# Neighbour-masked attention, then a top-two mixture-of-experts layer over 4096 tokens

A Trainium2 kernel in Tile, and a series of changes to it. Each change is traced through the code, then its result is given.

The shapes are N = 4096 tokens, D = 512 and E = 8 experts, so there are 32 query tiles and `DC` is 4; the first phase normalises and projects the tokens and lists the neighbour keys of each query tile. The second phase steps through `items`, one own-tile item and `listed[i]` listed items per query tile: `fetch` gathers keys, values and mask rows nine items ahead, TensorE multiplies, ScalarE takes the exponential and VectorE applies the mask. `later` finishes each query tile in six pieces and runs one routing job, if any is left, in each step that is not busy; the routed rows of a group sit in the two-slot tag `rows` and go to `xs_d` by scatters queued in `waiting`, while `W1` is loaded slice by slice. If a list was too short or a sum left its range, `redo` starts a dense fallback; the last phase then runs the experts over `xs_d`. The framework orders all conflicting accesses to tiles, except the pairs of writes to `xs_d` that `declare_no_dep` releases.

## The inputs

The reference program's inputs, by name, type and shape:

~~~text
x: float32 [4096, 512]
adj: float32 [4096, 4096]
L0_gnn_Wks: float32 [8, 512, 64]
L0_gnn_Wqs: float32 [8, 512, 64]
L0_gnn_Wvs: float32 [8, 512, 64]
L0_gnn_Wo: float32 [8, 64, 512]
L0_ffn_Wg: float32 [512, 8]
L0_ffn_bg: float32 [8]
L0_ffn_W1: float32 [8, 512, 512]
L0_ffn_b1: float32 [8, 512]
L0_ffn_W2: float32 [8, 512, 512]
L0_ffn_b2: float32 [8, 512]
~~~

## The kernel

This version passes the check below. Parts that the changes do not touch are left out, as marked.

~~~python
import math
from contextlib import ExitStack
import concourse.bass as bass
import concourse.tile as tile
from concourse import mybir
from concourse.bass import ts
from concourse.masks import make_identity
from concourse._compat import with_exitstack
F32 = mybir.dt.float32
BF16 = mybir.dt.bfloat16
I32 = mybir.dt.int32
AF = mybir.ActivationFunctionType
ALU = mybir.AluOpType
AX = mybir.AxisListType
PSUM = bass.MemoryType.PSUM
DRAM = bass.MemoryType.DRAM
P = 128
EPS = 1e-5
IDENTITY_BIAS = 0.01
MASK_VAL = 1e16
LISTED = [
    28, 20, 18, 16, 15, 14, 13, 13, 12, 12, 11, 11, 11, 10, 10, 10,
    10, 10, 9, 9, 9, 9, 9, 9, 9, 8, 8, 8, 8, 8, 8, 8,
]
@with_exitstack
def kernel_body(
# ... lines 27 to 36 left out
    bg: bass.AP,
    W1: bass.AP,
    b1: bass.AP,
    W2: bass.AP,
    b2: bass.AP,
    out: bass.AP,
):
    nc = tc.nc
    N, D = x.shape
    H, KD = Wo.shape[0], Wo.shape[1]
    E, _, HID = W1.shape
    DC = D // P
    HC = HID // P
    NT = N // P
    TB = 512
    NTB = N // TB
    TPB = TB // P
    NP = H * KD // P
    KV = 2 * H * KD
    SP, PE = mybir.EngineType.SP, mybir.EngineType.PE
    DIAG = math.exp(IDENTITY_BIAS)
    LOW, HIGH = 1e-25, 1e37
    R = N + P
    NB = (2 * N + E * (P - 1)) // P
    W = D + 4
    listed = [min(n, NT) for n in LISTED]
    at = [sum(listed[:i]) for i in range(NT + 1)]
    const = ctx.enter_context(tc.tile_pool(name="const", bufs=1))
    dram = ctx.enter_context(tc.tile_pool(name="dram", bufs=1, space=DRAM))
    qT_d = dram.tile([P, NP, N], F32, name="qT_d")
    kT_d = dram.tile([P, NP, N], F32, name="kT_d")
    kv_d = dram.tile([N + 1, KV], F32, name="kv_d")
    xs_d = dram.tile([E * R + P, W], F32, name="xs_d")
    adjT_rows = adjT.rearrange("i k q -> (i k) q")
    ident = const.tile([P, P], F32, name="ident")
    make_identity(nc, ident)
    ones = const.tile([P, P], BF16, name="ones")
    nc.vector.memset(ones, 1.0)
    below = const.tile([P, P], BF16, name="below")
# ... lines 76 to 79 left out
    number = const.tile([P, 1], F32, name="number")
    nc.gpsimd.iota(number, pattern=[[0, 1]], base=0, channel_multiplier=1,
                   allow_small_or_imprecise_dtypes=True)
    key_of = const.tile([P, at[NT]], I32, name="key_of")
    mask_of = const.tile([P, at[NT]], I32, name="mask_of")
    longer = const.tile([P, NT], F32, name="longer")
    fine = const.tile([P, NT, 2], F32, name="fine")
    wo = const.tile([P, NP, D], F32, name="wo")
    Q4 = P // 4
    wg = const.tile([P, DC, Q4], F32, name="wg")
    nc.vector.memset(wg, 0.0)
    bg_sb = const.tile([P, E], F32, name="bg_sb")
    gather4 = const.tile([P, E], F32, name="gather4")
# ... lines 93 to 95 left out
    start_e = const.tile([P, E], F32, name="start_e")
    nc.gpsimd.iota(start_e, pattern=[[R, E]], base=0, channel_multiplier=0,
                   allow_small_or_imprecise_dtypes=True)
    before = const.tile([P, E, E], F32, name="before")
    nc.vector.memset(before, 0.0)
    for e in range(1, E):
        nc.vector.memset(before[:, e, :e], 1.0)
    kth = const.tile([P, 2, E], F32, name="kth")
    nc.vector.memset(kth[:, 0], 0.0)
    nc.vector.memset(kth[:, 1], 1.0)
    ids = const.tile([P, NT], F32, name="ids")
    nc.gpsimd.iota(ids, pattern=[[P, NT]], base=0, channel_multiplier=1,
                   allow_small_or_imprecise_dtypes=True)
    count = const.tile([P, E], BF16, name="count")
    nc.vector.memset(count, 0.0)
    nth = const.tile([P, NB], F32, name="nth")
    nc.gpsimd.iota(nth, pattern=[[1, NB]], base=0, channel_multiplier=0,
                   allow_small_or_imprecise_dtypes=True)
    full = const.tile([P, NT], F32, name="full")
    nc.gpsimd.iota(full, pattern=[[P, NT]], base=0, channel_multiplier=0,
                   allow_small_or_imprecise_dtypes=True)
    first = const.tile([P, NB], F32, name="first")
    table = const.tile([1, 2 * NB + E], I32, name="table")
    redo = const.tile([1, 1], I32, name="redo")
    def mean_var(pool, mv, xin, name):
        stats = pool.tile([P, nc.vector.BN_STATS_DIM], F32, tag="stats", name=f"stats_{name}")
        nc.vector.bn_stats(stats, xin)
        nc.vector.bn_aggr(mv[:, :2], stats)
    def inverse_root(mv):
        m, v, r, t = (mv[:, :, j] for j in range(4))
        nc.vector.tensor_scalar_add(v, v, EPS)
        nc.vector.tensor_scalar(
            r.bitcast(I32), v.bitcast(I32), -0.5, float(0x5F3759DF), op0=ALU.mult, op1=ALU.add
        )
        for _ in range(3):
            nc.vector.scalar_tensor_tensor(t, r, -0.5, r, op0=ALU.mult, op1=ALU.mult)
            nc.vector.tensor_mul(t, t, v)
            nc.vector.scalar_tensor_tensor(r, t, 1.5, r, op0=ALU.add, op1=ALU.mult)
        nc.vector.scalar_tensor_tensor(t, m, -1.0, r, op0=ALU.mult, op1=ALU.mult)
    def normalize(dst, xin, mv):
        nc.scalar.activation(dst, xin, AF.Identity, bias=mv[:, 3:4], scale=mv[:, 2:3])
    def transposed(psum, dst, src, name, tag="pt"):
        pt = psum.tile([P, DC, P], F32, tag=tag, name=f"pt_{name}")
        for c in range(DC):
            nc.tensor.transpose(pt[:, c, :], src[:, ts(c, P)], ident)
        nc.scalar.copy(dst, pt)
    C = N // P
    G = 4
    NX = C + 3
    CHUNK = 14
    with tc.tile_pool(name="adjT", bufs=3) as ap, tc.tile_pool(
        name="wqkv", bufs=1
    ) as wp, tc.tile_pool(name="p1", bufs=3) as work, tc.tile_pool(
        name="p1b", bufs=2
    ) as block, tc.tile_pool(name="lists", bufs=2) as lp, tc.tile_pool(
        name="ps1t", bufs=2, space=PSUM
    ) as ps_t, tc.tile_pool(name="ps1", bufs=3, space=PSUM) as ps, tc.tile_pool(
        name="ps1a", bufs=1, space=PSUM
    ) as ps_a, tc.tile_pool(
        name="ps1l", bufs=2, space=PSUM
    ) as ps_l, tc.manual_schedule():
        w = {n: wp.tile([P, DC, H * KD], F32, name=f"w{n}") for n in "kvq"}
        xts = {}
        def load_x(i):
            xts[i] = work.tile([P, D], F32, tag="xt", bufs=6, name=f"xt_{i}")
            nc.sync.dma_start(out=xts[i], in_=x[ts(i, P), :])
# ... lines 162 to 171 left out
        one_f = lp.tile([P, NT], F32, bufs=1, name="one_f")
        nc.vector.memset(one_f, 1.0)
        step = lp.tile([P, P], BF16, bufs=1, name="step")
# ... lines 175 to 178 left out
        other = lp.tile([P, NT], F32, bufs=1, name="other")
        part = lp.tile([P, NT], F32, bufs=1, name="part")
# ... lines 181 to 188 left out
        slots = lp.tile([P, max(listed) * P], F32, bufs=1, name="slots")
        nc.gpsimd.iota(slots, pattern=[[1, max(listed) * P]], base=0, channel_multiplier=0,
                       allow_small_or_imprecise_dtypes=True)
        slot_of = lp.tile([P, NT], F32, bufs=1, name="slot_of")
        nc.gpsimd.iota(slot_of, pattern=[[P, NT]], base=P, channel_multiplier=1,
                       allow_small_or_imprecise_dtypes=True)
        room = lp.tile([P, NT], F32, bufs=1, name="room")
        for i in range(NT):
            nc.gpsimd.memset(room[:, i : i + 1], float(listed[i] * P))
        again_c = lp.tile([P, G, C], F32, bufs=1, name="again_c")
        zero = lp.tile([1, KV], F32, bufs=1, name="zero")
        def list_constants():
            nc.vector.tensor_sub(step, ident, step)
            nc.vector.tensor_mul(other, other, part)
            nc.vector.tensor_scalar(other, other, -1.0, 1.0, op0=ALU.mult, op1=ALU.add)
            nc.vector.memset(again_c, 1.0)
            nc.vector.memset(again_c[:, :, 0:1], 0.0)
            nc.vector.memset(zero, 0.0)
            nc.sync.dma_start(out=kv_d[N : N + 1, :], in_=zero)
        adj_in, flags, base, row_x, started, rows_of = {}, {}, {}, {}, {}, {}
        def load_adj(i):
            adj_in[i] = ap.tile([P, C, P], F32, tag="a", name=f"adjT_{i}")
            nc.sync.dma_start(out=adj_in[i], in_=adjT[i, :N].rearrange("(p c) q -> p c q", c=C))
        def neighbours(i):
            g, j = divmod(i, G)
            if j == 0:
                flags[g] = lp.tile([P, G, C], F32, tag="flags", name=f"flags_{g}")
            nc.vector.tensor_reduce(flags[g][:, j, :], adj_in.pop(i), axis=AX.X, op=ALU.max)
        def count_1(g):
# ... lines 218 to 221 left out
            upto = lp.tile([P, G, C], F32, tag="upto", name=f"upto_{g}")
# ... lines 223 to 226 left out
            x_g = lp.tile([P, G, NX], BF16, tag="x", name=f"x_{g}")
            nc.vector.tensor_copy(x_g[:, :, :C], upto)
            row_x[g] = x_g
        def count_2(g):
            x_g = row_x[g]
            pb = ps_a.tile([P, 2, G], F32, tag="a", name=f"pb_{g}")
            nc.tensor.matmul(pb[:, 0], below, x_g[:, :, C - 1], start=True, stop=True)
            nc.tensor.matmul(pb[:, 1], ones, x_g[:, :, C - 1], start=True, stop=True)
            base[g] = pb
        def count_3(g):
            x_g, pb = row_x[g], base[g]
            b = lp.tile([P, G], F32, tag="base", name=f"base_{g}")
            nc.vector.tensor_copy(b, pb[:, 0])
            nc.vector.tensor_tensor(longer[:, ts(g, G)], pb[:, 1], room[:, ts(g, G)], op=ALU.is_gt)
            most = lp.tile([P, G, NT], F32, tag="most", name=f"most_{g}")
# ... lines 242 to 245 left out
            hi = lp.tile([P, G], F32, tag="hi", name=f"hi_{g}")
            nc.vector.tensor_reduce(hi, most, axis=AX.X, op=ALU.add)
            lo = lp.tile([P, G], F32, tag="lo", name=f"lo_{g}")
# ... lines 249 to 253 left out
        def steps(g):
            pd = ps_a.tile([P, G, NX], F32, tag="a", name=f"pd_{g}")
            nc.tensor.matmul(pd, step, row_x[g], start=True, stop=True)
            x_g = lp.tile([P, G, NX], BF16, tag="dx", name=f"dx_{g}")
            nc.scalar.copy(x_g, pd)
            row_x[g] = x_g
        def begun(i):
            g, j = divmod(i, G)
            n = listed[i] * P
            started[i] = lp.tile([P, n], BF16, tag="started", name=f"started_{i}")
            nc.gpsimd.tensor_scalar(
                started[i], slots[:, :n], base[g][:, j : j + 1], None, op0=ALU.is_ge
            )
        def chunks(i):
            return [(t0, min(CHUNK, listed[i] - t0)) for t0 in range(0, listed[i], CHUNK)]
        def list_rows(i, k):
            g, j = divmod(i, G)
            t0, m = chunks(i)[k]
            pr = ps_l.tile([P, CHUNK, NX], F32, tag="l", name=f"pr_{i}_{t0}")
            for t in range(m):
                nc.tensor.matmul(
                    pr[:, t, :], started[i][:, ts(t0 + t, P)], row_x[g][:, j, :],
                    start=True, stop=True,
                )
            rows_of[i, k] = pr
        def list_keys(i, k):
            t0, m = chunks(i)[k]
            pr = rows_of.pop((i, k))
            within = lp.tile([P, m], F32, tag="within", name=f"within_{i}_{t0}")
# ... lines 283 to 287 left out
            past = lp.tile([P, m, C], F32, tag="past", name=f"past_{i}_{t0}")
# ... lines 289 to 292 left out
            key = lp.tile([P, m], F32, tag="key", name=f"key_{i}_{t0}")
# ... lines 294 to 301 left out
        def tokens_1(i):
            b, t = divmod(i, TPB)
            if t == 0:
                mvs[b] = block.tile([P, TPB, 4], F32, tag="mv", name=f"mv_{b}")
            mean_var(work, mvs[b][:, t], xts[i], f"a{i}")
            if b == 0 and t == 0:
                inverse_root(mvs[b][:, :1])
            elif t == TPB - 1:
                inverse_root(mvs[b][:, int(b == 0) :])
        def tokens_2(i):
            b, t = divmod(i, TPB)
            xns[i] = work.tile([P, D], F32, tag="xn", name=f"xn_{i}")
            normalize(xns[i], xts.pop(i), mvs[b][:, t])
        def tokens_3(i):
            b, t = divmod(i, TPB)
            if t == 0:
                xTs[b] = block.tile([P, DC, TB], F32, tag="xT", name=f"xT_{b}")
            transposed(ps_t, xTs[b][:, :, ts(t, P)], xns.pop(i), f"a{i}")
        def lists_at(g, s):
            def rows(i):
                for k in range(len(chunks(i))):
                    list_rows(i, k)
                    if k:
                        list_keys(i, k - 1)
            def keys(i):
                list_keys(i, len(chunks(i)) - 1)
# ... lines 328 to 353 left out
        def project_kv(b, t):
            i = b * TPB + t
            row = work.tile([P, 2, H * KD], F32, tag="kv", name=f"kv_{i}")
            for s, n in enumerate("kv"):
                pv = ps.tile([P, H * KD], F32, tag="mm", name=f"p{n}_{i}")
                for c in range(DC):
                    nc.tensor.matmul(
                        pv, xTs[b][:, c, ts(t, P)], w[n][:, c, :],
                        start=(c == 0), stop=(c == DC - 1),
                    )
                nc.scalar.copy(row[:, s], pv)
            nc.sync.dma_start(out=kv_d[ts(i, P), :], in_=row.rearrange("p s d -> p (s d)"))
        def project_q(b, p, qT):
            pq = ps.tile([P, TB], F32, tag="mm", name=f"pq_{b}_{p}")
            for c in range(DC):
                nc.tensor.matmul(
                    pq, w["q"][:, c, ts(p, P)], xTs[b][:, c, :],
                    start=(c == 0), stop=(c == DC - 1),
                )
            nc.scalar.mul(qT[:, p, :], pq, KD ** -0.5)
# ... lines 374 to 386 left out
        for u in range(8 * NTB + 1):
# ... lines 388 to 395 left out
            if b < NTB:
# ... lines 397 to 405 left out
                else:
                    if s == 4:
                        qT = block.tile([P, NP, TB], F32, tag="qT", name=f"qT_{b}")
# ... lines 409 to 415 left out
            for f in due:
                f()
    def gate_0(pt, row):
        for c in range(DC):
            nc.tensor.transpose(pt[:, c, :], row[:, ts(c, P)], ident)
    def gate_1(i, xT, psum, tag):
        pg = psum.tile([P, P], F32, tag=tag, name=f"pg_{i}")
        for c in range(DC):
            nc.tensor.matmul(
                pg[c * Q4 : (c + 1) * Q4], wg[:, c, :], xT[:, c, :], start=True, stop=True,
                tile_position=(0, c * Q4),
            )
        return pg
    def gate_2(i, pg, pool):
        l4 = pool.tile([P, P], F32, tag="l4", name=f"l4_{i}")
        nc.scalar.copy(l4, pg)
        return l4
    def gate_3(i, l4, psum, tag):
        pl = psum.tile([P, E], F32, tag=tag, name=f"pl_{i}")
        nc.tensor.matmul(pl, l4, gather4, start=True, stop=True)
        return pl
    def route_1(m, l, pool, name):
        own = l.unsqueeze(3).to_broadcast([P, m, E, E])
        other = l.unsqueeze(2).to_broadcast([P, m, E, E])
        ahead = pool.tile([P, m, E, E], F32, tag="ahead", name=f"ahead_{name}")
        nc.vector.tensor_tensor(ahead, other, own, op=ALU.is_gt)
        same = pool.tile([P, m, E, E], F32, tag="same", name=f"same_{name}")
# ... lines 443 to 445 left out
        rank = pool.tile([P, m, E], F32, tag="rank", name=f"rank_{name}")
        nc.vector.tensor_reduce(rank, ahead, axis=AX.X, op=ALU.add)
        chosen = pool.tile([P, m, E], BF16, tag="chosen", name=f"chosen_{name}")
        nc.vector.tensor_single_scalar(chosen, rank, 2.0, op=ALU.is_lt)
        counts = pool.tile([P, m, E], BF16, tag="counts", name=f"counts_{name}")
        nc.vector.tensor_copy(counts, count.unsqueeze(1).to_broadcast([P, m, E]))
        if m > 1:
            more = pool.tile([P, E], F32, tag="chosen_m", name=f"chosen_m_{name}")
# ... lines 454 to 460 left out
    def route_2(m, chosen, counts, psum, tag, name):
        pp = psum.tile([P, m, E], F32, tag=tag, name=f"pp_{name}")
        nc.tensor.matmul(pp, below, chosen, start=True, stop=False)
        for j in range(m - 1):
            nc.tensor.matmul(
                pp[:, j + 1 :], ones,
                chosen[:, j].unsqueeze(1).to_broadcast([P, m - 1 - j, E]),
                start=False, stop=False,
            )
        nc.tensor.matmul(pp, ones, counts, start=False, stop=True)
        return pp
    def route_3(m, l, rank, pp, rows, pool, name):
        place = pool.tile([P, m, E], F32, tag="place", name=f"place_{name}")
        nc.vector.tensor_add(place, pp, start_e.unsqueeze(1).to_broadcast([P, m, E]))
        is_k = pool.tile([P, m, 2, E], F32, tag="is_k", name=f"is_k_{name}")
        nc.vector.tensor_tensor(
            is_k, rank.unsqueeze(2).to_broadcast([P, m, 2, E]),
            kth.unsqueeze(1).to_broadcast([P, m, 2, E]), op=ALU.is_equal,
        )
        part = pool.tile([P, m, 2, E], F32, tag="part", name=f"part_{name}")
        top = pool.tile([P, m, 2], F32, tag="top", name=f"top_{name}")
        nc.vector.tensor_mul(part, is_k, l.unsqueeze(2).to_broadcast([P, m, 2, E]))
        nc.vector.tensor_reduce(top, part, axis=AX.X, op=ALU.add)
        slot = pool.tile([P, m, 2], F32, tag="slot", name=f"slot_{name}")
        nc.vector.tensor_mul(is_k, is_k, place.unsqueeze(2).to_broadcast([P, m, 2, E]))
        nc.vector.tensor_reduce(slot, is_k, axis=AX.X, op=ALU.add)
        slot_i = pool.tile([P, m, 2], I32, tag="slot_i", name=f"slot_i_{name}")
        nc.vector.tensor_copy(slot_i, slot)
        less = pool.tile([P, m], F32, tag="less", name=f"less_{name}")
        nc.vector.tensor_sub(less, top[:, :, 1], top[:, :, 0])
        nc.scalar.activation(less, less, AF.Exp)
        more = pool.tile([P, m], F32, tag="more", name=f"more_{name}")
        nc.vector.tensor_scalar_add(more, less, 1.0)
        nc.vector.reciprocal(more, more)
        nc.vector.tensor_mul(rows[:, :, D + 1], less, more)
        nc.vector.tensor_sub(rows[:, :, D + 2], more, rows[:, :, D + 1])
        nc.vector.tensor_copy(rows[:, :, D + 3], slot[:, :, 0])
        return slot_i
    scatters = []
    def route_4(rows, slot_i, j, k, at_once=False):
        s = nc.gpsimd.indirect_dma_start(
            out=xs_d, out_offset=bass.IndirectOffsetOnAxis(ap=slot_i[:, j, k : k + 1], axis=0),
            in_=rows[:, j, :], in_offset=None,
        )
        for t in scatters[: len(scatters) - at_once]:
            tc.declare_no_dep(s.ins, t.ins, reason="other rows")
        scatters.append(s)
    why = "computed from counts that sum to 2 N"
    def finish_routing(pool, psum, blank):
        pn = psum.tile([P, E], F32, name="pn")
        nc.tensor.matmul(pn, ones, count, start=True, stop=True)
        many = pool.tile([P, E], F32, name="many")
        nc.vector.tensor_copy(many, pn)
        more = pool.tile([P, E, NT], F32, name="more")
# ... lines 515 to 518 left out
        tiles_e = pool.tile([P, E], F32, name="tiles_e")
        nc.vector.tensor_reduce(tiles_e, more, axis=AX.X, op=ALU.add)
        none = pool.tile([P, E], F32, name="none")
        nc.vector.memset(none, 0.0)
        upto = pool.tile([P, E], F32, name="upto_e")
# ... lines 524 to 526 left out
        past = pool.tile([P, NB, E], F32, name="past_e")
# ... lines 528 to 531 left out
        expert = pool.tile([P, NB], F32, name="expert")
# ... lines 533 to 546 left out
        nc.vector.tensor_add(first, first, number.to_broadcast([P, NB]))
        nc.sync.dma_start(out=xs_d[E * R : E * R + P, :], in_=blank)
        for e in range(E):
            last = nc.values_load(
                table[:, 2 * NB + e : 2 * NB + e + 1], engines=(SP,), min_val=e * R,
                max_val=e * R + N, skip_runtime_bounds_check_because=why,
            )
            s = nc.sync.dma_start(out=xs_d[bass.ds(last, P), :], in_=blank)
            for t in scatters:
                tc.declare_no_dep(s.ins, t.ins, reason="other rows")
            scatters.append(s)
    w1_cm = tc.tile_pool(name="w1", bufs=1)
    w1p = w1_cm.__enter__()
    w1 = w1p.tile([P, E, DC, HID], F32, name="w1")
    blank = w1p.tile([P, W], F32, name="blank")
    nc.vector.memset(blank, 0.0)
    nc.gpsimd.iota(blank[:, D : D + 1].bitcast(I32), pattern=[[0, 1]], base=N,
                   channel_multiplier=1)
    nc.sync.dma_start(out=out[N : N + P, :], in_=blank[:, :D])
    AHEAD = 9
    GROUPS = [4] * (NT // 4 - 1) + [2, 1, 1]
    with tc.tile_pool(name="kv", bufs=AHEAD + 1) as kvp, tc.tile_pool(
        name="p2", bufs=4
    ) as work, tc.tile_pool(name="p2a", bufs=2) as two, tc.tile_pool(
        name="p2o", bufs=1
    ) as single, tc.tile_pool(name="p3", bufs=2) as small, tc.tile_pool(
        name="ps_s", bufs=3, space=PSUM
    ) as ps_s, tc.tile_pool(name="ps_o", bufs=1, space=PSUM) as ps_o, tc.tile_pool(
        name="ps_k", bufs=1, space=PSUM
    ) as ps_k, tc.tile_pool(name="ps_e", bufs=2, space=PSUM) as ps_e:
        order = tc.manual_schedule()
        order.__enter__()
        ones32 = single.tile([P, Q4], F32, name="ones32")
        nc.vector.memset(ones32, 1.0)
        eye_d = single.tile([P, P], F32, name="eye_d")
        nc.vector.tensor_scalar_mul(eye_d, ident, DIAG)
        half_q = single.tile([P, 2, Q4], F32, name="half_q")
        nc.vector.memset(half_q, 0.0)
        spread = single.tile([P, NP, P], F32, name="spread")
# ... lines 586 to 588 left out
        for p in range(NP):
            u, j = divmod(p, 2)
            for r in range(2):
                row = (2 * u + r) * Q4 + j * Q4 // 2
                nc.vector.tensor_copy(
                    spread[:, p, r * KD : (r + 1) * KD],
                    ident[:, row : row + 1].to_broadcast([P, KD]),
                )
        q_in, x_in, kv, mask, kT, es, po, acc = {}, {}, {}, {}, {}, {}, {}, {}
        items = [(i, c) for i in range(NT) for c in range(-1, listed[i])]
        group_of, groups = {}, []
        for m in GROUPS:
            i0 = sum(GROUPS[: len(groups)])
            groups.append((i0, m))
            for i in range(i0, i0 + m):
                group_of[i] = len(groups) - 1
        def load_q(i):
            q_in[i] = two.tile([P, NP, P], F32, tag="q", name=f"q_{i}")
            nc.sync.dma_start(out=q_in[i], in_=qT_d[:, :, ts(i, P)])
        def load_x(i):
            x_in[i] = two.tile([P, D], F32, tag="xt", name=f"xr_{i}")
            nc.sync.dma_start(out=x_in[i], in_=x[ts(i, P), :])
        def fetch(n):
            i, c = items[n]
            kv[n] = kvp.tile([P, KV], F32, tag="kv", name=f"kv_{i}_{c}")
            mask[n] = kvp.tile([P, P], F32, tag="mask", name=f"mask_{i}_{c}")
            if c < 0:
                nc.sync.dma_start(out=kv[n], in_=kv_d[ts(i, P), :])
                nc.sync.dma_start(out=mask[n], in_=adjT[i, ts(i, P), :])
                return
            s = slice(at[i] + c, at[i] + c + 1)
            for to, src, of in ((kv[n], kv_d, key_of), (mask[n], adjT_rows, mask_of)):
                nc.gpsimd.indirect_dma_start(
                    out=to, out_offset=None, in_=src,
                    in_offset=bass.IndirectOffsetOnAxis(ap=of[:, s], axis=0),
                )
            if waiting and n % 3 == 0:
                waiting.pop(0)[1]()
        waiting = []
        def turn(n):
            kT[n] = work.tile([P, NP, P], F32, tag="kT", bufs=3, name=f"kT_{n}")
            pk = ps_k.tile([P, 2, TB], F32, tag="k", name=f"pk_{n}")
            for p in range(NP):
                for r in range(2):
                    half = slice(r * KD, (r + 1) * KD)
                    nc.tensor.transpose(
                        pk[:, r, ts(p, KD)], kv[n][half, ts(p, P)], ident[half, half]
                    )
            nc.scalar.copy(
                kT[n].rearrange("k p (r j) -> k r p j", r=2),
                pk[:, :, : NP * KD].rearrange("k r (p j) -> k r p j", p=NP),
            )
        def scores(n):
            i, c = items[n]
            s = [ps_s.tile([P, NP, P], F32, tag="s", name=f"s{r}_{i}_{c}") for r in range(2)]
            k = kT.pop(n)
            for p in range(NP):
                for r in range(2):
                    rows = slice(r * KD, (r + 1) * KD)
                    nc.tensor.matmul(
                        s[r][:, p, :], k[rows, p, :], q_in[i][rows, p, :],
                        start=True, stop=True,
                    )
            if c < 0:
                e = two.tile([P, 2 * NP, P], F32, tag="acc", name=f"acc_{i}")
                acc[i] = e
            else:
                e = work.tile([P, 2 * NP, P], F32, tag="e", name=f"e_{i}_{c}")
            for r in range(2):
                nc.scalar.activation(e[:, r * NP : (r + 1) * NP], s[r], AF.Exp)
            es[n] = e
        def masked(n):
            e, m = es[n], mask.pop(n)
            if items[n][1] < 0:
                nc.vector.tensor_max(m, m, eye_d)
            nc.vector.tensor_mul(e, e, m.unsqueeze(1).to_broadcast([P, 2 * NP, P]))
        def values(n):
            i, c = items[n]
            e = es.pop(n)
            if c < 0:
                po[i] = ps_o.tile([P, NP, P], F32, tag="o", name=f"po_{i}")
            v = kv.pop(n)[:, H * KD :]
            for p in range(NP):
                for r in range(2):
                    h = 2 * p + r
                    nc.tensor.matmul(
                        po[i][r * KD : (r + 1) * KD, p, :], v[:, ts(h, KD)], e[:, r * NP + p, :],
                        start=(c < 0 and p == 0), stop=(c == listed[i] - 1),
                        skip_group_check=True,
                    )
            if c >= 0:
                nc.vector.tensor_add(acc[i], acc[i], e)
        osb, sums, rinv, rb, py, mv, row, lg, x2T, l4 = ({} for _ in range(10))
        ranks, slots_i = {}, {}
        LAST = 6
        jobs = []
        first_of_step = []
        def piece(i, k):
# ... lines 687 to 689 left out
            if k == 1:
                sums[i] = ps_e.tile([P, P], F32, tag="e", name=f"sums_{i}")
                a = acc.pop(i)
                for t in range(2):
                    for q in range(4):
                        u, r = divmod(q, 2)
                        nc.tensor.matmul(
                            sums[i][q * Q4 : (q + 1) * Q4], half_q[:, t],
                            a[:, r * NP + 2 * u + t, :], start=(t == 0), stop=(t == 1),
                            tile_position=(0, q * Q4), skip_group_check=True,
                        )
            if k == 2:
                rinv[i] = single.tile([P, P], F32, tag="rinv", name=f"rinv_{i}")
                nc.vector.reciprocal(rinv[i], sums[i])
                test = single.tile([P, P], F32, tag="test", name=f"test_{i}")
                nc.scalar.activation(test, sums.pop(i), AF.Copy, accum_out=fine[:, i, 0:1])
                load_x(i)
            if k == 3:
                rb[i] = ps_e.tile([P, NP, P], F32, tag="e", name=f"rb_{i}")
                for p in range(NP):
                    nc.tensor.matmul(rb[i][:, p], spread[:, p], rinv[i], start=True, stop=True)
                test = single.tile([P, P], F32, tag="test", name=f"test2_{i}")
                nc.scalar.activation(test, rinv.pop(i), AF.Copy, accum_out=fine[:, i, 1:2])
            if k == 4:
                nc.vector.tensor_mul(osb[i], osb[i], rb.pop(i))
            if k == 5:
                py[i] = ps_e.tile([P, D], F32, tag="e", name=f"py_{i}")
                o = osb.pop(i)
                for p in range(NP):
                    nc.tensor.matmul(
                        py[i], o[:, p, :], wo[:, p, :], start=(p == 0), stop=(p == NP - 1)
                    )
            if k == 6:
                if j == 0:
                    while waiting and waiting[0][0] < g - 1:
                        waiting.pop(0)[1](True)
                    row[g] = small.tile([P, m, W], F32, tag="rows", name=f"rows_{g}")
                    lg[g] = small.tile([P, m, E], F32, tag="l", name=f"l_{g}")
                    mv[g] = small.tile([P, m, 4], F32, tag="mv", name=f"mv_{g}")
                    nc.vector.tensor_copy(
                        row[g][:, :, D].bitcast(I32), ids[:, i0 : i0 + m]
                    )
                y = row[g][:, j, :D] if m > 1 else x_in[i]
                nc.vector.tensor_add(y, x_in[i], py.pop(i))
                nc.sync.dma_start(out=out[ts(i, P), :], in_=y)
                mean_var(small, mv[g][:, j], y, f"b{i}")
                if j == m - 1:
                    jobs.extend(route(g))
                if m > 1:
                    x_in.pop(i)
        def route(g):
            i0, m = groups[g]
            def norm(j):
                y = row[g][:, j, :D]
                normalize(y, y if m > 1 else x_in.pop(i0), mv[g][:, j])
            def start():
                inverse_root(mv[g])
                return lambda: norm(0)
            def turn_x(j):
                pt = ps_e.tile([P, DC, P], F32, tag="e", name=f"pt_b{i0 + j}")
                gate_0(pt, row[g][:, j, :D])
                def then():
                    x2T[j] = single.tile([P, DC, P], F32, tag="x2T", name=f"x2T_{i0 + j}")
                    nc.scalar.copy(x2T[j], pt)
                return then
            def product(j):
                pg = gate_1(i0 + j, x2T.pop(j), ps_e, "e")
                def then():
                    l4[j] = gate_2(i0 + j, pg, single)
                return then
            def logits(j):
                pl = gate_3(i0 + j, l4.pop(j), ps_e, "e")
                def then():
                    nc.vector.tensor_add(lg[g][:, j], pl, bg_sb)
                    if j + 1 < m:
                        norm(j + 1)
                return then
            def rank():
                ranks[g] = route_1(m, lg[g], small, f"{g}")
            def place():
                r, chosen, counts = ranks.pop(g)
                pp = route_2(m, chosen, counts, ps_e, "e", f"{g}")
                def then():
                    slots_i[g] = route_3(m, lg.pop(g), r, pp, row[g], small, f"{g}")
                    for t in range(m):
                        for s in range(2):
                            waiting.append((g, lambda at_once=False, t=t, s=s: route_4(
                                row[g], slots_i[g], t, s, at_once)))
                return then
            todo = [start]
            for j in range(m):
                todo += [lambda j=j: turn_x(j), lambda j=j: product(j), lambda j=j: logits(j)]
            return todo + [rank, place]
        left = []
        def begin():
            while first_of_step:
                first_of_step.pop(0)()
        def later(n):
            busy = False
            for n0, i in left:
                piece(i, n - n0)
                busy = busy or n - n0 in (1, 3, 5)
            if jobs and not busy:
                then = jobs.pop(0)()
                if then:
                    first_of_step.append(then)
        load_q(0)
        for n in range(AHEAD):
# ... lines 798 to 803 left out
        loads = [(e, c) for e in range(E) for c in range(DC)]
        for n, (i, c) in enumerate(items):
            begin()
            if n + AHEAD < len(items):
                fetch(n + AHEAD)
            if c == 2 and i + 1 < NT:
                load_q(i + 1)
            if n >= 60 and n % 8 == 0 and loads:
                e, d = loads.pop(0)
                nc.sync.dma_start(out=w1[:, e, d], in_=W1[e, ts(d, P), :])
            if c < 0 and i:
                osb[i - 1] = single.tile([P, NP, P], F32, tag="o", bufs=2, name=f"o_{i - 1}")
                nc.scalar.copy(osb[i - 1], po.pop(i - 1))
            if n + 3 < len(items):
                turn(n + 3)
            if n + 2 < len(items):
                scores(n + 2)
            values(n)
            later(n)
            if n + 2 < len(items):
                masked(n + 2)
            if c == listed[i] - 1:
                left.append((n, i))
        order.__exit__(None, None, None)
        osb[NT - 1] = single.tile([P, NP, P], F32, tag="o", bufs=2, name=f"o_{NT - 1}")
        nc.scalar.copy(osb[NT - 1], po.pop(NT - 1))
        n = len(items)
        while n <= len(items) + LAST or jobs or first_of_step:
            begin()
            later(n)
            while waiting:
                waiting.pop(0)[1]()
            n += 1
        bad = small.tile([P, NT, 3], F32, name="bad")
# ... lines 838 to 840 left out
        least = small.tile([P, 1], F32, name="least")
        nc.vector.tensor_reduce(least, bad, axis=AX.XY, op=ALU.min)
        nc.vector.tensor_single_scalar(least, least, 0.5, op=ALU.is_lt)
        pf = ps_e.tile([P, 1], F32, tag="e", name="pf")
        nc.tensor.matmul(pf[:1], least, ones32[:, :1], start=True, stop=True)
        nc.vector.tensor_copy(redo, pf[:1])
    w2_cm = tc.tile_pool(name="w2", bufs=1)
    w2p = w2_cm.__enter__()
    w2 = w2p.tile([P, E, HC, D], F32, name="w2")
    for e in range(E):
        nc.scalar.dma_start(out=w2[:, e], in_=W2[e].rearrange("(c p) f -> p c f", p=P))
    with tc.tile_pool(name="end", bufs=1) as pool, tc.tile_pool(
# ... lines 853 to 858 left out
    with tc.If(again > 0):
        with tc.tile_pool(name="g0", bufs=1) as one, tc.tile_pool(
            name="g0t", bufs=1, space=PSUM
        ) as ps_t, tc.For_i(0, N, P) as t0:
            k = one.tile([P, D], F32, name="gkr")
            nc.sync.dma_start(out=k, in_=kv_d[bass.ds(t0, P), : H * KD])
            kt = one.tile([P, NP, P], F32, name="gkT")
            transposed(ps_t, kt, k, "gk")
            nc.sync.dma_start(out=kT_d[:, :, bass.ds(t0, P)], in_=kt)
        v_d = kv_d[:N, H * KD :].rearrange("(c p) d -> p c d", p=P)
        with tc.tile_pool(name="g1", bufs=1) as one, tc.tile_pool(
            name="g2", bufs=2
        ) as work, tc.tile_pool(name="gs", bufs=2, space=PSUM) as ps_s, tc.tile_pool(
            name="gt", bufs=2, space=PSUM
        ) as ps_t, tc.tile_pool(name="go", bufs=1, space=PSUM) as ps_o, tc.tile_pool(
            name="ge", bufs=1, space=PSUM
        ) as ps_e, tc.For_i(0, N, P) as t0:
            q = one.tile([P, NP, P], F32, name="gq")
            nc.sync.dma_start(out=q, in_=qT_d[:, :, bass.ds(t0, P)])
            xt = one.tile([P, D], F32, name="gx")
            nc.sync.dma_start(out=xt, in_=x[bass.ds(t0, P), :])
            po = ps_o.tile([P, H, KD], F32, name="gpo")
            rinv = one.tile([P, H], F32, name="grinv")
            for h in range(H):
                pr, r0 = divmod(h * KD, P)
                s = one.tile([P, N], F32, tag="gs", name=f"gs_{h}")
                nc.sync.dma_start(out=s, in_=adj[bass.ds(t0, P), :])
                d = s[:, bass.ds(t0, P)]
                nc.vector.tensor_max(d, d, ident)
# ... lines 888 to 892 left out
                for j in range(N // TB):
                    k = work.tile([P, TB], F32, tag="gk", name=f"gk_{h}_{j}")
                    nc.sync.dma_start(out=k, in_=kT_d[:, pr, ts(j, TB)])
                    pss = ps_s.tile([P, TB], F32, tag="s", name=f"gps_{h}_{j}")
                    nc.tensor.matmul(
                        pss, q[r0 : r0 + KD, pr, :], k[r0 : r0 + KD, :],
                        start=True, stop=True,
                    )
                    new = work.tile([P, 1], F32, tag=f"top{j}", name=f"gtop_{h}_{j}")
                    nc.vector.tensor_tensor_reduce(
                        out=s[:, ts(j, TB)], in0=pss, in1=s[:, ts(j, TB)], scale=1.0,
                        scalar=-3.0e38 if top is None else top,
                        op0=ALU.add, op1=ALU.max, accum_out=new,
                    )
                    top = new
                neg = work.tile([P, 1], F32, tag="neg", name=f"gneg_{h}")
                nc.vector.tensor_scalar_mul(neg, top, -1.0)
                total = work.tile([P, 1], F32, tag="total", name=f"gtotal_{h}")
                nc.scalar.activation(s, s, AF.Exp, bias=neg, accum_out=total)
                nc.vector.reciprocal(rinv[:, h : h + 1], total)
                for g in range(NT // TPB):
                    vh = work.tile([P, TPB, KD], F32, tag="gv", name=f"gv_{h}_{g}")
                    nc.sync.dma_start(out=vh, in_=v_d[:, ts(g, TPB), ts(h, KD)])
                    pt = ps_t.tile([P, TPB, P], F32, tag="t", name=f"gpt_{h}_{g}")
                    for j in range(TPB):
                        nc.tensor.transpose(pt[:, j, :], s[:, ts(g * TPB + j, P)], ident)
                    sT = work.tile([P, TPB, P], F32, tag="sT", name=f"gsT_{h}_{g}")
                    nc.vector.tensor_copy(sT, pt)
# ... lines 921 to 926 left out
            o = one.tile([P, H, KD], F32, name="go")
            nc.vector.tensor_mul(o, po, rinv.unsqueeze(2).to_broadcast([P, H, KD]))
            oT = one.tile([P, NP, P], F32, name="goT")
            transposed(ps_e, oT, o.rearrange("p h k -> p (h k)"), "go")
            py = ps_e.tile([P, D], F32, tag="y", name="gpy")
# ... lines 932 to 939 left out
        with tc.tile_pool(name="g3", bufs=1) as one, tc.tile_pool(
            name="g3p", bufs=1, space=PSUM
        ) as psum:
            now = one.tile([P, 1], F32, name="gnow")
            nc.vector.tensor_copy(now, number)
            with tc.For_i(0, N, P) as t0:
                xt = one.tile([P, D], F32, name="gx2")
                nc.sync.dma_start(out=xt, in_=out[bass.ds(t0, P), :])
                rows = one.tile([P, 1, W], F32, name="grows")
                nc.vector.tensor_copy(rows[:, :, D].bitcast(I32), now)
                nc.vector.tensor_scalar_add(now, now, float(P))
                m = one.tile([P, 1, 4], F32, name="gmv")
# ... lines 952 to 954 left out
                xT = one.tile([P, DC, P], F32, name="gx2T")
                transposed(psum, xT, rows[:, 0, :D], "g", "a")
                lg4 = gate_2("g", gate_1("g", xT, psum, "b"), one)
                l = one.tile([P, 1, E], F32, name="gl")
# ... lines 959 to 966 left out
        with tc.tile_pool(name="g4", bufs=1) as pool, tc.tile_pool(
# ... lines 968 to 970 left out
    with tc.tile_pool(name="p4", bufs=2) as work, tc.tile_pool(
        name="ps_x", bufs=2, space=PSUM
    ) as ps_x, tc.tile_pool(name="ps_h", bufs=2, space=PSUM) as ps_h, tc.tile_pool(
        name="ps_t", bufs=2, space=PSUM
    ) as ps_t, tc.tile_pool(name="ps_y", bufs=2, space=PSUM) as ps_y:
        rows, es, xTs, bs, hs, hTs = {}, {}, {}, {}, {}, {}
        def fetch(b):
            e = nc.values_load(
                table[:, b : b + 1], engines=(SP, PE), min_val=0, max_val=E - 1,
                skip_runtime_bounds_check_because=why,
            )
            f = nc.values_load(
                table[:, NB + b : NB + b + 1], engines=(SP,), min_val=0, max_val=E * R,
                skip_runtime_bounds_check_because=why,
            )
            r = work.tile([P, W], F32, tag="row", bufs=5, name=f"r_{b}")
            nc.sync.dma_start(out=r, in_=xs_d[bass.ds(f, P), :])
            bb = work.tile([P, 2, D], F32, tag="bb", bufs=4, name=f"bb_{b}")
            nc.sync.dma_start(out=bb[:, 0], in_=b1[bass.ds(e, 1), :].partition_broadcast(P))
            nc.sync.dma_start(out=bb[:, 1], in_=b2[bass.ds(e, 1), :].partition_broadcast(P))
            rows[b], es[b], bs[b] = r, e, bb
        def turn(b):
            xT = work.tile([P, DC, P], F32, tag="xT", name=f"xT4_{b}")
            transposed(ps_x, xT, rows[b], f"e{b}")
            xTs[b] = xT
        def hidden(b):
            ph = ps_h.tile([P, HID], F32, tag="h", name=f"ph_{b}")
            for c in range(DC):
                nc.tensor.matmul(
                    ph, xTs[b][:, c, :], w1[:, bass.ds(es[b], 1), c, :],
                    start=(c == 0), stop=(c == DC - 1),
                )
            h = work.tile([P, HID], F32, tag="h", name=f"h_{b}")
            nc.vector.tensor_add(h, ph, bs[b][:, 0])
            nc.scalar.activation(h, h, AF.Gelu)
            hs[b] = h
        def turn_hidden(b):
            pt = ps_t.tile([P, HC, P], F32, tag="t", name=f"pht_{b}")
            for c in range(HC):
                nc.tensor.transpose(pt[:, c, :], hs[b][:, ts(c, P)], ident)
            hT = work.tile([P, HC, P], F32, tag="hT", name=f"hT_{b}")
            nc.vector.tensor_copy(hT, pt)
            hTs[b] = hT
        def second(b):
            r = rows[b]
            gate = work.tile([P, 2], F32, tag="gate", name=f"gate_{b}")
# ... lines 1017 to 1023 left out
            py = ps_y.tile([P, D], F32, tag="y", name=f"py_{b}")
# ... lines 1025 to 1029 left out
            y = work.tile([P, D], F32, tag="y", bufs=3, name=f"y_{b}")
# ... lines 1031 to 1055 left out
_INS = [
# ... lines 1057 to 1059 left out
SPARE = 128
_OUTS = [((4096 + SPARE, 512), "float32")]
def kernel(**inputs):
# ... lines 1063 to 1074 left out
    for name in _INS:
        a = _np.ascontiguousarray(inputs[name])
        arrays[f"in_{name}_dram"] = a
        args.append(
            nc.dram_tensor(
# ... lines 1080 to 1082 left out
    for i, (shape, dtype) in enumerate(_OUTS):
        dt = _mybir.dt.from_np(_np.dtype(dtype))
        args.append(nc.dram_tensor(f"out_{i}_dram", shape, dt, kind="ExternalOutput").ap())
# ... lines 1086 to 1090 left out
~~~

## The check

Each version is built for the chip and then run in the instruction-level simulator with its race detector on. The run must end, and the outputs must be finite and agree with the reference within bounds. A version can fail by a data race (a PSUM bank conflict among them), a semaphore race, a deadlock, NaN or inf, wrong values, a read of memory that it has not written, or a refusal by the build. The simulator fills memory that was never written with NaN and refuses most reads of bytes that still belong to an earlier tile. Tile gives a tile its slot at its first write; tiles of one tag take their slots in the order in which the code first writes them, while other ready work may be reordered; a deadlock over slots is found when the kernel is built.

## Change 1, to the kernel above

~~~diff
--- before.py
+++ after.py
@@ -18,10 +18,7 @@
 EPS = 1e-5
 IDENTITY_BIAS = 0.01
 MASK_VAL = 1e16
-LISTED = [
-    28, 20, 18, 16, 15, 14, 13, 13, 12, 12, 11, 11, 11, 10, 10, 10,
-    10, 10, 9, 9, 9, 9, 9, 9, 9, 8, 8, 8, 8, 8, 8, 8,
-]
+LISTED = [8]*32
 @with_exitstack
 def kernel_body(
     ctx: ExitStack,
@@ -808,7 +805,7 @@
                 fetch(n + AHEAD)
             if c == 2 and i + 1 < NT:
                 load_q(i + 1)
-            if n >= 60 and n % 8 == 0 and loads:
+            if n >= 56 and n % 7 == 0 and loads:
                 e, d = loads.pop(0)
                 nc.sync.dma_start(out=w1[:, e, d], in_=W1[e, ts(d, P), :])
             if c < 0 and i:
~~~

The change sets all 32 entries of `LISTED` to 8 and issues the `W1` loads every seventh item from item 56 instead of every eighth from item 60. Two things are to be checked: whether `loads` is empty before the loop over the shortened `items` ends, and whether every query tile whose neighbours exceed its `room` is marked in `longer` so that `redo` sends it to the fallback.

`listed` becomes 8 for each of the 32 tiles, and each tile has one own-tile item and eight listed ones, so `items` has 288 entries and n ends at 287. `loads` has E * DC = 32 pairs. The condition holds at 56, 63 and so on up to 287, from 7 * 8 to 7 * 41, which is 34 steps. The last pair leaves at n = 273, so every slice of `w1` has its load before `hidden`.

`room` is filled from the same list, with `float(listed[i] * P)` = 1024 per tile. `count_2` multiplies `ones` by `x_g[:, :, C - 1]`, whose entries count at most C = 32 keys and are exact in BF16. `count_3` compares that total with `room` by `ALU.is_gt` into `longer[:, ts(g, G)]`, and eight groups of four fill all 32 columns. The threshold follows the shortened lists, and the diff leaves the way from `longer` to `redo` alone. The fallback walks `For_i(0, N, P)` over dense `adj` rows, so a marked tile is recomputed whatever its list length. Fewer fetches pop scatters between groups, but the unchanged drain before `row[g]` still issues what is left of group `g - 2`.

Verdict: it passes the check.

Result: the version passed the check.

## Change 2, to the kernel above

~~~diff
--- before.py
+++ after.py
@@ -497,12 +497,12 @@
         nc.vector.tensor_copy(rows[:, :, D + 3], slot[:, :, 0])
         return slot_i
     scatters = []
-    def route_4(rows, slot_i, j, k, at_once=False):
+    def route_4(rows, slot_i, j, k):
         s = nc.gpsimd.indirect_dma_start(
             out=xs_d, out_offset=bass.IndirectOffsetOnAxis(ap=slot_i[:, j, k : k + 1], axis=0),
             in_=rows[:, j, :], in_offset=None,
         )
-        for t in scatters[: len(scatters) - at_once]:
+        for t in scatters:
             tc.declare_no_dep(s.ins, t.ins, reason="other rows")
         scatters.append(s)
     why = "computed from counts that sum to 2 N"
@@ -721,8 +721,6 @@
                     )
             if k == 6:
                 if j == 0:
-                    while waiting and waiting[0][0] < g - 1:
-                        waiting.pop(0)[1](True)
                     row[g] = small.tile([P, m, W], F32, tag="rows", name=f"rows_{g}")
                     lg[g] = small.tile([P, m, E], F32, tag="l", name=f"l_{g}")
                     mv[g] = small.tile([P, m, 4], F32, tag="mv", name=f"mv_{g}")
@@ -773,8 +771,7 @@
                     slots_i[g] = route_3(m, lg.pop(g), r, pp, row[g], small, f"{g}")
                     for t in range(m):
                         for s in range(2):
-                            waiting.append((g, lambda at_once=False, t=t, s=s: route_4(
-                                row[g], slots_i[g], t, s, at_once)))
+                            waiting.append((g, lambda t=t, s=s: route_4(row[g], slots_i[g], t, s)))
                 return then
             todo = [start]
             for j in range(m):
~~~

The change removes `at_once` from `route_4` and its callers, along with the loop that empties older groups from `waiting` before `row[g]` is allocated. Two things are to be checked: whether the pops in `fetch` issue all scatters of group `g - 2` before `row[g]` is first written, and whether all scatters left without mutual dependencies write different rows of `xs_d`.

The tag `rows` has two slots, so `row[g]` takes the slot of `row[g - 2]`. `begin` queues eight scatters each for groups 0 to 5 at steps 109, 168, 218, 264, 308 and 348. `row[2]` to `row[7]` are first written at 163, 212, 256, 297, 337 and 373, and listed fetches with `n % 3 == 0` give at least nine pops in each interval.

Group 6 is queued at 385, where the last fetch, `fetch(394)`, pops nothing, and `row[8]` is written at 391. The tail issues the eight scatters. They read `row[6]` and `slots_i[6]`, finished at step 385, and `fetch(394)` uses buffers freed by step 384. Being ready without `row[8]`, they may run ahead of its write and free the slot. Group 7 is issued in the tail at step 399, before `row[9]` at 400.

`route_2` adds the products with `below`, `ones` and `counts` into a token's place within its expert. `start_e` adds `e * R`, with R = 4224 above the 4096 tokens of a full expert, and `is_k` picks ranks 0 and 1, two experts. Every scatter has its own rows, so no order among them is needed.

Verdict: it passes the check.

Result: the version passed the check.

## Change 3, to the kernel above

~~~diff
--- before.py
+++ after.py
@@ -773,8 +773,7 @@
                     slots_i[g] = route_3(m, lg.pop(g), r, pp, row[g], small, f"{g}")
                     for t in range(m):
                         for s in range(2):
-                            waiting.append((g, lambda at_once=False, t=t, s=s: route_4(
-                                row[g], slots_i[g], t, s, at_once)))
+                            waiting.append((g, lambda t=t, s=s: route_4(row[g], slots_i[g], t, s)))
                 return then
             todo = [start]
             for j in range(m):
@@ -808,7 +807,7 @@
                 fetch(n + AHEAD)
             if c == 2 and i + 1 < NT:
                 load_q(i + 1)
-            if n >= 60 and n % 8 == 0 and loads:
+            if n >= 56 and n % 7 == 0 and loads:
                 e, d = loads.pop(0)
                 nc.sync.dma_start(out=w1[:, e, d], in_=W1[e, ts(d, P), :])
             if c < 0 and i:
~~~

The change drops the `at_once` parameter from the lambdas queued in `waiting` and issues the `W1` loads every seventh item from item 56. Two things are to be checked: whether each call of a queued lambda, including the drain's `waiting.pop(0)[1](True)`, gives `route_4` the intended `t` and `s`, and whether `loads` is emptied before `hidden` reads `w1`.

Each entry is now `lambda t=t, s=s: route_4(row[g], slots_i[g], t, s)`, with `t` as its first parameter. The drain's `waiting.pop(0)[1](True)` binds `t` to True, index 1. It meets entries at g = 8: group 6 is queued at step 385, the last fetch, `fetch(394)`, pops nothing because 394 % 3 is 1, and at step 391 all eight are waiting.

Entries (0, 0) and (1, 0) both become `rows[:, 1, :]` through `slot_i[:, 1, 0:1]`. The first and third drained scatters write the same rows of `xs_d`, and with `at_once` False `declare_no_dep` drops the edge between them. The Trainium skill, "DMA: Bandwidth & Descriptors", says that sharing an engine and queue does not order two DMAs' writes. Their bytes are equal, so this overlap alone would not harm a chip. Columns 0, 2 and 3 of group 6 are never scattered, which would, but the expert phase reads those rows only later.

`loads` has 32 pairs, and 56 to 392 in sevens gives 49 steps, so `w1` is complete. The unordered writes to `xs_d` decide.

Verdict: it fails with a data race.

Result: the version failed with a data race.

~~~text
RaceCondition: Single-core race (core 0)
WRITE(xs_d_63) without proper synchronization with prior op WRITE(xs_d_63) that updates DMASW6_49 to 1552, but this WRITE only waited on DMASW6_49 >= 1536. Both are SDMA packets (numbered per (queue, engine) ring, over the whole run, in the order their producers registered them): prior is packet #774 on SWDGE queue 0 (qPoolDynamic) engine 0; current is packet #776 on SWDGE queue 0 (qPoolDynamic) engine 0: same ring (engine 0), but no packet from #774 up to (not including) #776 carries DMB or WB, and a bit on the later packet itself orders nothing before it. Remedy: DMB or WB on the earlier pac [cut]
[cut]
~~~

## Change 4, on top of change 2

~~~diff
--- before.py
+++ after.py
@@ -721,6 +721,8 @@
                     )
             if k == 6:
                 if j == 0:
+                    while waiting and waiting[0][0] < g - 1:
+                        waiting.pop(0)[1]()
                     row[g] = small.tile([P, m, W], F32, tag="rows", name=f"rows_{g}")
                     lg[g] = small.tile([P, m, E], F32, tag="l", name=f"l_{g}")
                     mv[g] = small.tile([P, m, 4], F32, tag="mv", name=f"mv_{g}")
@@ -805,7 +807,7 @@
                 fetch(n + AHEAD)
             if c == 2 and i + 1 < NT:
                 load_q(i + 1)
-            if n >= 60 and n % 8 == 0 and loads:
+            if n >= 56 and n % 7 == 0 and loads:
                 e, d = loads.pop(0)
                 nc.sync.dma_start(out=w1[:, e, d], in_=W1[e, ts(d, P), :])
             if c < 0 and i:
~~~

The change adds a loop that empties older groups from `waiting` before `row[g]` is allocated and issues the `W1` loads every seventh item from item 56. Two things are to be checked: whether that loop issues every scatter reading the `rows` slot that `row[g]` takes over, and whether scatters it issues back to back, with no dependency among them, write different rows of `xs_d`.

`waiting` is first in, first out, and its entries carry their group. The loop runs at `k == 6`, `j == 0`, just before `row[g]` is made, and pops while the head is older than g - 1. The tag `rows` has two slots, so `row[g]` replaces `row[g - 2]`. For g = 2 to 7 the pops in `fetch` have already issued group g - 2. Group 6 is queued at step 385, the last fetch pops nothing, and at g = 8, step 391, the loop issues all eight before the `tensor_copy` into `row[8]`. Group 7 is issued in the tail at step 399, and `row[9]` follows at 400. The calls pass no argument, so `t` and `s` keep their defaults.

A scatter's rows are `place`, the count of earlier tokens of the same expert from `route_2`, plus `start_e` = e * 4224, more than the 4096 tokens an expert can hold. `is_k` selects ranks 0 and 1, two experts. The eight scatters therefore touch different rows and need no edges. The `W1` loads have 49 steps, 56 to 392, for 32 pairs.

Verdict: it passes the check.

Result: the version passed the check.

## Change 5, on top of change 1

~~~diff
--- before.py
+++ after.py
@@ -805,7 +805,7 @@
                 fetch(n + AHEAD)
             if c == 2 and i + 1 < NT:
                 load_q(i + 1)
-            if n >= 56 and n % 7 == 0 and loads:
+            if n >= 60 and n % 8 == 0 and loads:
                 e, d = loads.pop(0)
                 nc.sync.dma_start(out=w1[:, e, d], in_=W1[e, ts(d, P), :])
             if c < 0 and i:
~~~

The change issues the `W1` loads every eighth item from item 60 instead of every seventh from item 56, with `LISTED` at 8 throughout. Two things are to be checked: whether the loop over `items` offers enough load steps to empty `loads`, and whether every slice of `w1` that `hidden` can select through `es[b]` is written before its matmul reads it.

In the version it starts from, `listed` is 8 for all 32 tiles, so `items` has 32 * 9 = 288 entries and n ends at 287. `loads` holds 8 * 4 = 32 pairs, ordered by expert and then by chunk. `n >= 60 and n % 8 == 0` holds at 64, 72 and so on up to 280, from 8 * 8 to 8 * 35, which is 28 steps. Each step pops one pair. The 28 pairs cover experts 0 to 6, and (7, 0) to (7, 3) stay in `loads` when the loop ends.

In the last phase `fetch` takes `e` from `table` with `max_val=E - 1`, which is 7, and `hidden` multiplies by `w1[:, bass.ds(es[b], 1), c, :]`. One token that ranks expert 7 first or second is enough for such a tile. `w1p` is opened after the first phase's pools, `wqkv` among them, have closed, so it can take over their space. `w1[:, 7]` received no DMA, so the matmul reads bytes that still belong to an earlier tile. A chip would multiply by those stale bytes and produce wrong outputs for expert 7.

Verdict: it reads memory that it has not written, or goes out of bounds.

Result: the version read memory that it had not written, or went out of bounds.

~~~text
RuntimeError: Attempt to read data for sbuf tensor w1_2391 (id: 416) accessed memory that's potentially conflicting with
  - wv_143 (line 154, id: 29)
~~~
